# A change to a kernel

A Trainium2 kernel in Tile for eight cores. Each change is traced through the code before it is run; then its result is given, and at the end why.

## The inputs

From the reference program:

~~~python
kernel_name = 'mk_conv_preact_d2_conv_nchw256_r2_dc9fe8'
~~~

The reference program's inputs, by name, type and shape, before any split over the cores:

~~~text
x: bfloat16 [2, 128, 128, 128]
L0_conv_Wa: bfloat16 [128, 128]
L0_conv_ba: bfloat16 [128]
L0_conv_Wb: bfloat16 [128, 128]
L0_conv_bb: bfloat16 [128]
L0_conv_Wg: bfloat16 [128, 128]
L0_conv_bg: bfloat16 [128]
L0_conv_Wo: bfloat16 [128, 128]
L0_conv_bo: bfloat16 [128]
L1_conv_w_off: bfloat16 [18, 128, 3, 3]
L1_conv_b_off: bfloat16 [18]
L1_conv_w_def: bfloat16 [128, 128, 3, 3]
~~~

## The kernel

This version passes the check below.

~~~python
from concourse import bass, mybir
from concourse.kernels.custom_comms.operand import get_peer_info
from concourse.libnrt import ArmIdentity
from concourse.masks import make_identity
BF = mybir.dt.bfloat16
F32 = mybir.dt.float32
ACT = mybir.ActivationFunctionType
ALU = mybir.AluOpType
H = 128
W = 128
C = 128
CL = 16
RQ = 32
RS = RQ + 6
ZW = 138
NBX = 22
NB = 23
BYS = [(0, 3), (3, 8)]
GB = [(e - a) * NB - 1 for a, e in BYS]
GP = [(e - a) * NB + (e - a) * NB % 2 for a, e in BYS]
ZPB = NB + 1 + 128
NCLS = 24
WIN = 120
MTS = 153
RAD = 2
EPS = 1e-5
THRESH = 2.0
I32 = mybir.dt.int32
NARM = 128
PIECES = [(0, 2), (2, 4), (4, 5), (5, 6), (6, 7), (7, 8)]
PA = {ArmIdentity(k, n=NARM).logical: ArmIdentity(k, n=NARM).pa for k in range(NARM)}
def input_shard_spec():
    return {"x": (None, ("core_a", "core_b", "hbm"), None, None)}
def kernel(tc, ins, outs):
    nc = tc.nc
    x = ins["x"]
    out = outs[0]
    with (
        tc.sbuf_pool(name="const", bufs=1) as const,
        tc.sbuf_pool(name="keep", bufs=1) as keep,
        tc.psum_pool(name="psum", bufs=1) as psum,
    ):
        def ps_f(name):
            return psum.tile([128, 512], F32, name=name, tag="f", bufs=5)
        def ps_t(name):
            return psum.tile([128, 1024], BF, name=name, tag="t", bufs=3)
        stage0 = tc.sbuf_pool(name="stage0", bufs=1)
        s0 = stage0.__enter__()
        xin = s0.tile([128, 2, CL, W], BF, name="xin")
        for g in range(4):
            for b in range(2):
                nc.sync.dma_start(
                    out=xin[:, b, 4 * g:4 * g + 4, :],
                    in_=x[b, 4 * g:4 * g + 4, :, :].rearrange("c h w -> h c w"),
                )
        wts = const.tile([128, 4, 128], BF, name="wts")
        bias = const.tile([128, 3], BF, name="bias")
        bbc = const.tile([128, 128], BF, name="bbc")
        boff = const.tile([1, 18], BF, name="boff")
        w18 = s0.tile([18, C, 9], BF, name="w18")
        wdn = s0.tile([128, C, 9], BF, name="wdn")
        for i, n in enumerate(["Wa", "Wg", "Wb"]):
            nc.scalar.dma_start(out=wts[:, i, :], in_=ins["L0_conv_" + n][:, :])
        for i, n in enumerate(["ba", "bg", "bo"]):
            nc.scalar.dma_start(out=bias[:, i:i + 1], in_=ins["L0_conv_" + n][:].unsqueeze(1))
        nc.scalar.dma_start(out=bbc[:], in_=ins["L0_conv_bb"][:].partition_broadcast(128))
        nc.scalar.dma_start(out=wts[:, 3, :], in_=ins["L0_conv_Wo"][:, :])
        nc.sync.dma_start(out=w18[:], in_=ins["L1_conv_w_off"][:, :, :, :].rearrange("j c a b -> j c (a b)"))
        nc.sync.dma_start(out=boff[:], in_=ins["L1_conv_b_off"][:].unsqueeze(0))
        nc.sync.dma_start(out=wdn[:], in_=ins["L1_conv_w_def"][:, :, :, :].rearrange("o c a b -> o c (a b)"))
        ident = const.tile([128, 128], BF, name="ident")
        make_identity(nc, ident[:])
        ones = const.tile([128, 128], F32, name="ones")
        nc.vector.memset(ones[:], 1.0 / 128.0)
        warm = const.tile([128, 1], BF, name="warm")
        nc.vector.memset(warm[:], 0.0)
        nc.scalar.activation(warm[:], warm[:], ACT.Sigmoid)
        mts = [keep.tile([128, NCLS * MTS + 8], BF, name="mt%d" % i) for i in range(3)]
        nc.vector.memset(mts[0][:], 0.0)
        e0 = const.tile([128, 128], BF, name="e0")
        nc.vector.memset(e0[:], 0.0)
        nc.vector.memset(e0[0:1, :], 1.0)
        z = keep.tile([128, 40, ZW], BF, name="z")
        zp = [keep.tile([128, 24, ZPB], BF, name="zp%d" % i) for i in range(2)]
        x1c = keep.tile([128, RQ, W], BF, name="x1c")
        osb = x1c
        x1t = keep.tile([128, 3 + 2 * H + 3, CL], BF, name="x1t")
        far = const.tile([128, 2], F32, name="far")
        nc.gpsimd.memset(far[:], 0.0)
        fars = const.tile([128, 8, 2], F32, name="fars")
        dcol = const.tile([128, 5], F32, name="dcol")
        mhalf = const.tile([128, 8], F32, name="mhalf")
        nc.gpsimd.memset(mhalf[:], -0.5)
        for d in range(5):
            nc.gpsimd.memset(dcol[:, d:d + 1], float(RAD - d))
        nc.gpsimd.memset(x1t[:, 0:3, :], 0.0)
        nc.gpsimd.memset(x1t[:, 259:262, :], 0.0)
        zd = tc.dram_tile([RS, ZW, C], BF, name="zd")
        zero = s0.tile([RS, 7 * C], BF, name="zero")
        nc.gpsimd.memset(zero[:], 0.0)
        nc.gpsimd.dma_start(out=zd[:, 0:3, :].rearrange("r w c -> r (w c)"), in_=zero[:, 0:3 * C])
        nc.gpsimd.dma_start(out=zd[:, 131:ZW, :].rearrange("r w c -> r (w c)"), in_=zero[:])
        recv = s0.tile([128, 8, RS * CL], BF, name="recv")
        ssend = const.tile([128, 8, 6, 4], F32, name="ssend")
        srecv = const.tile([128, 8, 24], F32, name="srecv")
        for S in range(8):
            b, q = S // 4, S % 4
            nc.gpsimd.memset(ssend[:, S, 2, :], -1.0e30 if q == 0 else 0.0)
            nc.gpsimd.memset(ssend[:, S, 3, :], -1.0e30 if q == 3 else 0.0)
            nc.gpsimd.memset(ssend[:, S, 4, :], float(b))
            nc.gpsimd.memset(ssend[:, S, 5, :], float(RQ * q))
        emask = const.tile([128, 32], F32, name="emask")
        nc.gpsimd.tensor_copy(emask[:], ident[:, 0:32])
        expand = const.tile([128, 32, 4], F32, name="expand")
        nc.gpsimd.tensor_copy(expand[:], ident[:, 0:32].unsqueeze(2).to_broadcast([128, 32, 4]))
        stat1 = const.tile([128, 8, 2], F32, name="stat1")
        stat2 = const.tile([128, 8, 2], F32, name="stat2")
        sc1 = const.tile([128, 2, 8], F32, name="sc1")
        sc2 = const.tile([128, 2, 8], F32, name="sc2")
        with tc.sbuf_pool(name="l0", bufs=2) as l0:
            gms = {}
            def comb_a(mv, u0, n):
                me, va = mv[:, u0:u0 + n, 0], mv[:, u0:u0 + n, 1]
                sq = l0.tile([128, 8], F32, name="sq")
                nc.gpsimd.tensor_tensor(sq[:, 0:n], me, me, op=ALU.mult)
                nc.gpsimd.tensor_tensor(va, sq[:, 0:n], va, op=ALU.add)
                ps = ps_t("pst")[:].bitcast(F32)
                nc.tensor.matmul(ps[:, 0:2 * n], lhsT=ones[:], rhs=mv[:, u0:u0 + n, :].rearrange("p n s -> p (n s)"), start=True, stop=True)
                gms[0] = ps
            def comb_b(u0, n, sc, negmean):
                gm = l0.tile([128, 16], F32, name="gm")
                nc.scalar.activation(gm[:, 0:2 * n], gms[0][:, 0:2 * n], ACT.Copy)
                gv = gm[:, 0:2 * n].rearrange("p (n s) -> p n s", s=2)
                sq = l0.tile([128, 8], F32, name="sq")
                nm = l0.tile([128, 8], F32, name="nm")
                nc.gpsimd.tensor_tensor(sq[:, 0:n], gv[:, :, 0], gv[:, :, 0], op=ALU.mult)
                nc.gpsimd.tensor_tensor(sq[:, 0:n], gv[:, :, 1], sq[:, 0:n], op=ALU.subtract)
                nc.gpsimd.tensor_scalar(sq[:, 0:n], sq[:, 0:n], 0.0, EPS, op0=ALU.max, op1=ALU.add)
                ins = nc.gpsimd.tensor_tensor(sc[:, 0, u0:u0 + n], sq[:, 0:n], mhalf[:, 0:n], op=ALU.pow)
                dst = sc[:, 1, u0:u0 + n] if negmean else nm[:, 0:n]
                nc.gpsimd.tensor_scalar(dst, gv[:, :, 0], -1.0, None, op0=ALU.mult)
                if not negmean:
                    nc.gpsimd.tensor_tensor(sc[:, 1, u0:u0 + n], dst, sc[:, 0, u0:u0 + n], op=ALU.mult)
                return ins
            def xu(u):
                return xin[:, u % 2, 4 * (u // 2):4 * (u // 2) + 4, :]
            def stats1(u):
                bs = l0.tile([128, 6], F32, name="bs")
                nc.vector.bn_stats(bs[:], xu(u).rearrange("p c w -> p (c w)"))
                nc.vector.bn_aggr(stat1[:, u, :], bs[:])
            live = {}
            def stage_a(u):
                ptr = ps_t("ptr")
                for j in range(4):
                    nc.tensor.transpose(ptr[:, j * 128:(j + 1) * 128], xu(u)[:, j, :], ident[:])
                pT = l0.tile([128, 512], BF, name="pT")
                nc.vector.tensor_scalar(pT[:], ptr[:, 0:512], sc1[:, 0, u:u + 1], sc1[:, 1, u:u + 1], op0=ALU.mult, op1=ALU.add)
                live[u] = [pT]
            def stage_b(u):
                pT, = live[u]
                pa = ps_f("pa")
                nc.tensor.matmul(pa[:], lhsT=wts[:, 0, :], rhs=pT[:], start=True, stop=True)
                pb = ps_f("pb")
                for j in range(4):
                    nc.tensor.matmul(pb[:, j * 128:(j + 1) * 128], lhsT=pT[:, j * 128:(j + 1) * 128], rhs=wts[:, 2, :], start=True, stop=True)
                pg = ps_f("pg")
                nc.tensor.matmul(pg[:], lhsT=wts[:, 1, :], rhs=pT[:], start=True, stop=True)
                aT = l0.tile([128, 512], BF, name="aT")
                nc.scalar.activation(aT[:], pa[:], ACT.Identity, bias=bias[:, 0:1])
                bm = l0.tile([128, 4, 128], BF, name="bm")
                pbv = pb[:].rearrange("p (c l) -> p c l", c=4)
                if u % 2:
                    nc.scalar.activation(bm[:], pbv, ACT.Copy)
                else:
                    nc.vector.tensor_tensor(bm[:], pbv, bbc[:].unsqueeze(1).to_broadcast([128, 4, 128]), op=ALU.add)
                gT = l0.tile([128, 512], BF, name="gT")
                nc.scalar.activation(gT[:], pg[:], ACT.Sigmoid, bias=bias[:, 1:2])
                live[u] = [aT, bm, gT]
            def stage_c(u):
                aT, bm, gT = live[u]
                pab = ps_f("pab")
                if u % 2:
                    nc.tensor.matmul(pab[:], lhsT=bbc[:], rhs=aT[:], start=True, stop=False)
                for j in range(4):
                    nc.tensor.matmul(pab[:, j * 128:(j + 1) * 128], lhsT=bm[:, j, :], rhs=aT[:, j * 128:(j + 1) * 128], start=(u % 2 == 0), stop=(j == 3 or u % 2 == 0))
                m = l0.tile([128, 512], BF, name="m")
                nc.vector.tensor_tensor(m[:], pab[:], gT[:], op=ALU.mult)
                live[u] = [m]
            def stage_d(u):
                m, = live.pop(u)
                b, g = u % 2, u // 2
                po = ps_f("po")
                nc.tensor.matmul(po[:], lhsT=wts[:, 3, :], rhs=m[:], start=True, stop=False)
                for j in range(4):
                    nc.tensor.matmul(po[:, j * 128:(j + 1) * 128], lhsT=xu(u)[:, j, :], rhs=ident[:], start=False, stop=(j == 3))
                nc.scalar.activation(
                    x1t[:, 3 + 128 * b:131 + 128 * b, 4 * g:4 * g + 4].rearrange("p h c -> p c h"),
                    po[:].rearrange("p (c h) -> p c h", c=4), ACT.Identity, bias=bias[:, 2:3])
                bs2 = l0.tile([128, 6], F32, name="bs2")
                nc.vector.bn_stats(bs2[:], po[:])
                nc.vector.bn_aggr(stat2[:, u, :], bs2[:])
                nc.gpsimd.tensor_tensor(stat2[:, u, 0:1], stat2[:, u, 0:1], bias[:, 2:3], op=ALU.add)
            def fill(u0, u1):
                g0, g1 = u0 // 2, u1 // 2
                for b in range(2):
                    nc.gpsimd.tensor_copy(
                        ssend[:, 4 * b:4 * b + 4, 0:2, g0:g1],
                        sc2[:].rearrange("p s (g b) -> p b s g", b=2)[:, b, :, g0:g1].unsqueeze(1).to_broadcast([128, 4, 2, g1 - g0]))
            stats1(0)
            comb_a(stat1, 0, 1)
            stats1(1)
            comb_b(0, 1, sc1, False)
            stats1(2)
            for t in range(11):
                if t >= 2 and t - 2 < 8:
                    stage_c(t - 2)
                if t < 8:
                    stage_a(t)
                if t == 0:
                    stats1(3)
                    comb_a(stat1, 1, 3)
                    stats1(4)
                    comb_b(1, 3, sc1, False)
                    stats1(5)
                if 1 <= t < 9:
                    stage_b(t - 1)
                if t == 1:
                    stats1(6)
                    stats1(7)
                    comb_a(stat1, 4, 4)
                if t >= 3:
                    stage_d(t - 3)
                if t == 2:
                    with tc.issue_after(comb_b(4, 4, sc1, False).ins):
                        nc.gpsimd.memset(mts[1][:], 0.0)
                        nc.gpsimd.memset(mts[2][:], 0.0)
                if t == 7:
                    comb_a(stat2, 0, 4)
                    comb_b(0, 4, sc2, True)
                    fill(0, 4)
                if t == 10:
                    comb_a(stat2, 4, 4)
                    comb_b(4, 4, sc2, True)
            with tc.collective(replica_groups=[list(range(8))], shared_outs=[recv[:], srecv[:]], sems=2) as cc:
                xs = x1t[:, 0:38, :]
                src = bass.AP(tensor=xs.tensor, offset=xs.offset, ap=[list(xs.ap[0]), [32 * CL, 8], [1, RS * CL]])
                inc0 = cc.remote_dma_broadcast_einops(recv[:], src, remote_sem=cc.sems[0], rearrange="R p S f -> S p R f")
                fill(4, 8)
                inc1 = cc.remote_dma_broadcast_einops(
                    srecv[:], ssend[:].rearrange("p r h c -> p r (h c)"), remote_sem=cc.sems[1], rearrange="R p S f -> S p R f")
                woff0 = l0.tile([128, 9, 18], BF, name="woff0", bufs=1)
                pt = ps_t("pw")
                for k in range(9):
                    nc.tensor.transpose(pt[:, k * 18:(k + 1) * 18], w18[:, :, 8 - k], ident[0:18, 0:18])
                nc.scalar.activation(woff0[:].rearrange("c k j -> c (k j)"), pt[:, 0:162], ACT.Copy)
                wd0 = l0.tile([128, 9, 128], BF, name="wd0", bufs=1)
                for h in range(2):
                    pt = ps_t("pw")
                    n = 5 if h == 0 else 4
                    for k in range(n):
                        nc.tensor.transpose(pt[:, k * 128:(k + 1) * 128], wdn[:, :, h * 5 + k], ident[:])
                    nc.scalar.activation(wd0[:, h * 5:h * 5 + n, :].rearrange("c k o -> c (k o)"), pt[:, 0:n * 128], ACT.Copy)
                brow = const.tile([128, NCLS, 18], BF, name="brow")
                nc.gpsimd.memset(brow[:], 0.0)
                nc.gpsimd.memset(z[:, :, 0:3], 0.0)
                nc.gpsimd.memset(z[:, :, 131:ZW], 0.0)
                nc.gpsimd.memset(z[:, RS:40, 3:131], 0.0)
                for G in range(2):
                    nc.gpsimd.memset(zp[G][:, :, (BYS[G][1] - BYS[G][0] + 1) * NB:ZPB], 0.0)
                    nc.gpsimd.memset(zp[G][:, 0:12, 0:NB], 0.0)
                cc.wait_inc(cc.sems[0], inc0, acquire=[recv[:]])
                cc.wait_inc(cc.sems[1], inc1, acquire=[srecv[:]])
            seq = tc.manual_schedule()
            seq.__enter__()
            nc.gpsimd.tensor_copy(brow[0:1, :, :], boff[:].unsqueeze(1).to_broadcast([1, NCLS, 18]))
            rowt = s0.tile([128, RS, C], BF, name="rowt")
            ztok = s0.tile([128, RS, C], BF, name="ztok")
            rv = recv[:].rearrange("p s (h c) -> p h s c", c=CL)
            groups = [(0, 8), (8, 16), (16, 24), (24, 32), (32, RS)]
            pzs = []
            for h0, h1 in groups:
                if h0 == 16:
                    sv = srecv[:].rearrange("p s (r g) -> p r s g", g=4)
                    sm = const.tile([128, 4, 8, 4], F32, name="sm")
                    nc.vector.tensor_tensor(
                        sm[:], sv[:, 0:4, :, :], emask[:].rearrange("p (s g) -> p s g", g=4).unsqueeze(1).to_broadcast([128, 4, 8, 4]), op=ALU.mult)
                    sr = const.tile([128, 4], F32, name="sr")
                    nc.vector.tensor_reduce(sr[:], sm[:].rearrange("p r s g -> p r (s g)"), axis=mybir.AxisListType.X, op=ALU.add)
                    pst = ps_t("pst2")[:].bitcast(F32)
                    nc.tensor.matmul(pst[:, 0:4], lhsT=expand[:].rearrange("p s j -> p (s j)"), rhs=sr[:], start=True, stop=True)
                    cst = const.tile([128, 4], F32, name="cst")
                    nc.vector.tensor_copy(cst[:], pst[:, 0:4])
                    nc.vector.tensor_scalar(cst[:, 2:4], cst[:, 2:4], cst[:, 1:2], None, op0=ALU.add)
                rdst = rowt[:, h0:h1, :].rearrange("p h (s c) -> p h s c", s=8)
                if h0 >= 24:
                    nc.scalar.activation(rdst, rv[:, h0:h1, :, :], ACT.Copy)
                else:
                    nc.vector.tensor_copy(rdst, rv[:, h0:h1, :, :])
                pz = ps_f("pz")[:].bitcast(BF)
                for r in range(h0, h1):
                    nc.tensor.transpose(pz[:, (r - h0) * 128:(r - h0 + 1) * 128], rowt[:, r, :], ident[:])
                pzs.append(pz[:, 0:(h1 - h0) * 128].rearrange("p (r w) -> p r w", w=128))
            nm3 = s0.tile([128, 3, 8, 4, 4], BF, name="nm3")
            for r in range(3):
                nmv = sv[:, 1, :, :].unsqueeze(3).to_broadcast([128, 8, 4, 4])
                if r == 0:
                    nc.gpsimd.tensor_copy(nm3[:, 0, :, :, :], nmv)
                else:
                    nc.gpsimd.tensor_tensor(
                        nm3[:, r, :, :, :], nmv, sv[:, 1 + r, :, :].unsqueeze(3).to_broadcast([128, 8, 4, 4]), op=ALU.add)
            nmv = nm3[:].rearrange("p r s g j -> p r (s g j)")
            def zrows(gi, eng):
                r0, r1 = groups[gi]
                for a, e, col in ((r0, min(r1, 3), 2), (max(r0, 3), min(r1, 35), 1), (max(r0, 35), r1, 3)):
                    if a >= e:
                        continue
                    dst, src = z[:, a:e, 3:131], pzs[gi][:, a - r0:e - r0, :]
                    if eng == "a":
                        nc.scalar.activation(dst, src, ACT.Relu, bias=cst[:, col:col + 1])
                    else:
                        nc.vector.tensor_scalar(dst, src, cst[:, col:col + 1], 0.0, op0=ALU.add, op1=ALU.max)
            def resid(gi, eng):
                r0, r1 = groups[gi]
                a, e = max(r0, 3), min(r1, 35)
                dst, src = x1c[:, a - 3:e - 3, :], pzs[gi][:, a - r0:e - r0, :]
                if eng == "a":
                    nc.scalar.activation(dst, src, ACT.Copy)
                else:
                    nc.vector.tensor_copy(dst, src)
            def tokens(r0, r1, eng):
                for a, e, row in ((r0, min(r1, 3), 1), (max(r0, 3), min(r1, 35), 0), (max(r0, 35), r1, 2)):
                    if a < e:
                        nc.vector.tensor_tensor(
                            ztok[:, a:e, :], rowt[:, a:e, :], nmv[:, row, :].unsqueeze(1).to_broadcast([128, e - a, C]), op=ALU.add)
                if eng == "a":
                    nc.scalar.activation(ztok[:, r0:r1, :], ztok[:, r0:r1, :], ACT.Relu)
                else:
                    nc.vector.tensor_scalar(ztok[:, r0:r1, :], ztok[:, r0:r1, :], 0.0, None, op0=ALU.max)
                nc.sync.dma_start(out=zd[r0:r1, 3:131, :].rearrange("r w c -> w r c"), in_=ztok[:, r0:r1, :])
            zt = z[:, 0:1, 0:1]
            def zview(row, ap):
                return bass.AP(tensor=zt.tensor, offset=zt.offset + row, ap=[list(zt.ap[0])] + ap)
            def phase_copy(G, yph, eng):
                b0, b1 = BYS[G][0] + (yph < 2), BYS[G][1] + 1
                n = b1 - b0
                j0 = (b0 - BYS[G][0]) * NB
                dst = zp[G][:, yph * 6:yph * 6 + 6, j0:j0 + n * NB].rearrange("p x (y j) -> p x y j", j=NB)
                src = zview((4 * b0 + yph) * ZW, [[1, 6], [4 * ZW, n], [6, NB]])
                if eng == "a":
                    nc.scalar.activation(dst, src, ACT.Copy)
                elif eng == "v":
                    nc.vector.tensor_copy(dst, src)
                else:
                    nc.gpsimd.tensor_copy(dst, src)
            woff = const.tile([128, 9, 18], BF, name="woff")
            wd = const.tile([128, 9, 128], BF, name="wd")
            zrows(0, "v")
            zrows(1, "a")
            zrows(2, "v")
            nc.vector.tensor_scalar(woff[:], woff0[:], cst[:, 0:1], None, op0=ALU.mult)
            for yph, eng in ((2, "a"), (3, "v"), (0, "a"), (1, "v")):
                phase_copy(0, yph, eng)
            zrows(3, "a")
            zrows(4, "v")
            for yph in (2, 3, 0, 1):
                phase_copy(1, yph, "g")
            tokens(0, 14, "v")
            resid(0, "a")
            resid(1, "a")
            tokens(14, RS, "v")
            nc.gpsimd.tensor_scalar(wd[:], wd0[:], cst[:, 0:1], None, op0=ALU.mult)
            for gi in range(2, 5):
                resid(gi, "a")
        stage0.__exit__(None, None, None)
        with tc.sbuf_pool(name="l1", bufs=2, reuse_waits="tile") as l1:
            msb = [l1.tile([WIN, 216, GP[i]], BF, name="msb%d" % i, bufs=1) for i in range(2)]
            hats = [None, None]
            pos = [None, None]
            def offsets(G):
                po = ps_f("poff")
                pos[G] = po
                nc.tensor.matmul(po[:, 0:432], lhsT=e0[:], rhs=brow[:].rearrange("p c j -> p (c j)"), start=True, stop=False)
                pv = po[:, 0:432].rearrange("p (y x j) -> p y x j", y=4, x=6)
                for ry in range(-1, 5):
                    for rx in range(-1, 7):
                        y0, y1 = max(ry - 1, 0), min(ry + 1, 3) + 1
                        x0, x1 = max(rx - 1, 0), min(rx + 1, 5) + 1
                        wv = woff[:].rearrange("c (a b) j -> c a b j", a=3)[:, y0 - ry + 1:y1 - ry + 1, x0 - rx + 1:x1 - rx + 1, :]
                        sy, sx = 3 + ry, 3 + rx
                        st = (sy // 4) * NB + sx // 6
                        lhs = zp[G][:, (sy % 4) * 6 + sx % 6, st:st + 128]
                        nc.tensor.matmul(pv[:, y0:y1, x0:x1, :], lhsT=lhs, rhs=wv, start=False, stop=(ry == 4 and rx == 6))
            tts = {}
            def make_hat(G, d):
                if d == 0:
                    tts[G] = l1.tile([128, 5, 432], F32, name="tt", tag="S")
                    hats[G] = l1.tile([128, 5, NCLS, 9, 2], BF, name="hat")
                tt = tts[G]
                hv = hats[G][:].rearrange("p d c k a -> p d (c k a)")
                nc.scalar.activation(tt[:, d, :], pos[G][:, 0:432], ACT.Abs, bias=dcol[:, d:d + 1])
                nc.vector.tensor_scalar(hv[:, d, :], tt[:, d, :], 1.0, -1.0, op0=ALU.min, op1=ALU.add)
            def far_max(G):
                nc.vector.tensor_reduce(far[0:GB[G], G:G + 1], tts[G][0:GB[G], RAD, :], axis=mybir.AxisListType.X, op=ALU.max)
            def products(G, k, eng):
                hat = hats[G]
                mt = mts[k % 3]
                gb = GB[G]
                hv = hat[0:gb, :, :, k, :].rearrange("p d c a -> p c d a")
                hy = hv[:, :, :, 0:1].to_broadcast([gb, NCLS, 5, 5])
                hx = hv[:, :, :, 1].unsqueeze(2).to_broadcast([gb, NCLS, 5, 5])
                d0 = mt[0:gb, 26:27]
                o = bass.AP(tensor=d0.tensor, offset=d0.offset, ap=[list(d0.ap[0]), [MTS, NCLS], [12, 5], [1, 5]])
                eng.tensor_tensor(o, hy, hx, op=ALU.mult)
            def mt_group(G, k, h, eng):
                ky, kx = k // 3, k % 3
                off = (2 - ky) * 12 + 2 - kx
                mt = mts[k % 3]
                gb, gp = GB[G], GP[G]
                ptr = ps_t("pm")
                for i in range(8):
                    c = 8 * h + i
                    st = 26 + c * MTS - ((c // 6 + 2) * 12 + c % 6 + 2) + off
                    nc.tensor.transpose(ptr[:, i * gp:i * gp + gb], mt[:, st:st + 128], ident[:, 0:gb])
                c0 = k * NCLS + 8 * h
                dst = msb[G][:, c0:c0 + 8, 0:gb]
                src = ptr[0:WIN, 0:8 * gp].rearrange("p (c b) -> p c b", c=8)[:, :, 0:gb]
                if eng == "a":
                    nc.scalar.activation(dst, src, ACT.Copy)
                else:
                    nc.vector.tensor_copy(dst, src)
            xws = {}
            def window(by):
                xw = l1.tile([WIN, NBX, 128], BF, name="xw", bufs=5)
                for r in range(10):
                    zs = zd[4 * by + r:4 * by + r + 1, 0:12, :]
                    src = bass.AP(tensor=zs.tensor, offset=zs.offset, ap=[[C, 12], [6 * C, NBX], [1, C]])
                    nc.sync.dma_start(out=xw[12 * r:12 * r + 12, :, :], in_=src)
                xws[by] = xw
            Ss = {}
            def samp(by, bx, eng):
                G = 0 if by < BYS[0][1] else 1
                byl = by - BYS[G][0]
                if bx == 0:
                    Ss[by] = l1.tile([128, 36, 132], BF, name="S", tag="S")
                sp = ps_f("sp")
                for i in range(2):
                    nc.tensor.matmul(sp[:, i * 216:(i + 1) * 216], lhsT=xws[by][:, bx + i, :],
                                     rhs=msb[G][:, :, byl * NB + bx + i], start=True, stop=True)
                src = sp[:, 0:432].rearrange("p (i m x) -> p m i x", i=2, x=6)
                dst = Ss[by][:, :, 6 * bx:6 * bx + 12].rearrange("p m (i x) -> p m i x", i=2)
                if eng == "a":
                    nc.scalar.activation(dst, src, ACT.Copy)
                else:
                    nc.vector.tensor_copy(dst, src)
            def wdef(by):
                pw = ps_f("pwd")
                for k in range(9):
                    nc.tensor.matmul(pw[:], lhsT=wd[:, k, :], rhs=Ss[by][:, 4 * k:4 * k + 4, 0:128], start=(k == 0), stop=(k == 8))
                nc.vector.tensor_tensor(
                    osb[:, 4 * by:4 * by + 4, :], pw[:].rearrange("p (y x) -> p y x", y=4), x1c[:, 4 * by:4 * by + 4, :], op=ALU.add)
            stg = [tc.dram_tile([8, 128, 4 * (p1 - p0) * W], BF, name="stg%d" % i) for i, (p0, p1) in enumerate(PIECES)]
            outv = out[:, :, :, :].rearrange("b o (q r) w -> b q o r w", q=4)
            with tc.collective(replica_groups=[list(range(8))], shared_outs=[s[:, :, :] for s in stg] + [fars[:]], sems=len(PIECES) + 1) as cc:
                def ship(i):
                    p0, p1 = PIECES[i]
                    r0, r1 = 4 * p0, 4 * p1
                    for arm in tc.SwitchCoreId(engines=[mybir.EngineType.Pool, mybir.EngineType.SP], n=NARM):
                        rank = arm.logical % 8
                        base = arm.logical - rank
                        src = osb[:, r0:r1, :].rearrange("p r w -> p (r w)")
                        if rank:
                            peer = get_peer_info(PA[arm.logical], PA[base])
                            cc.remote_dma(stg[i][rank, :, :], src, remote_sem=cc.sems[i], pid=peer.peer_pid,
                                          routing_id=peer.peer_routing_id, dma_engine_mask=peer.peer_dma_mask)
                        else:
                            if i == 0:
                                cc.wait_entry_barrier(synchronizes=[])
                            inc = sum(bin(get_peer_info(PA[base + r], PA[base]).peer_dma_mask).count("1") for r in range(1, 8))
                            cc.wait_inc(cc.sems[i], inc, acquire=[stg[i][:, :, :]])
                            nc.sync.dma_start(out=outv[0, 0, :, r0:r1, :].rearrange("o r w -> o (r w)"), in_=src)
                            nc.sync.dma_start(out=outv[0, 1:4, :, r0:r1, :].rearrange("q o r w -> q o (r w)"), in_=stg[i][1:4, :, :])
                            nc.sync.dma_start(out=outv[1, :, :, r0:r1, :].rearrange("q o r w -> q o (r w)"), in_=stg[i][4:8, :, :])
                for by in range(5):
                    window(by)
                offsets(0)
                for d in range(5):
                    make_hat(0, d)
                for k in range(3):
                    products(0, k, nc.gpsimd if k % 2 else nc.vector)
                offsets(1)
                for k in range(9):
                    for h in range(3):
                        mt_group(0, k, h, "v" if (3 * k + h) % 2 else "a")
                    if k + 3 < 9:
                        products(0, k + 3, nc.gpsimd if k % 2 == 0 else nc.vector)
                    if k == 3:
                        far_max(0)
                    if 4 <= k:
                        make_hat(1, k - 4)
                for k in range(3):
                    products(1, k, nc.vector if k == 0 else nc.gpsimd)
                fill = []
                for k in range(9):
                    fill += [lambda k=k, h=h: mt_group(1, k, h, "v") for h in range(3)]
                    if k + 3 < 9:
                        fill += [lambda k=k: products(1, k + 3, nc.gpsimd)]
                n = NBX // 2
                done = 0
                for by in range(9):
                    for i in range(n):
                        if by < 8:
                            samp(by, 2 * i, ("v" if i % 4 == 3 else "a") if by < 3 else ("va"[i % 2]))
                        want = min(len(fill), max(0, by * n + i - 3) * len(fill) // (3 * n - 6))
                        while done < want:
                            fill[done]()
                            done += 1
                        if i == 2 and by >= 1:
                            wdef(by - 1)
                            for j, (p0, p1) in enumerate(PIECES):
                                if p1 == by:
                                    ship(j)
                    if by < 3:
                        window(by + 5)
                    if by == 2:
                        far_max(1)
                        inc = cc.remote_dma_broadcast_einops(
                            fars[:], far[:], remote_sem=cc.sems[len(PIECES)], repeat="R p f -> S p R f")
                    if by == 5:
                        cc.wait_inc(cc.sems[len(PIECES)], inc, acquire=[fars[:]])
                        fm = const.tile([128, 2], F32, name="fm")
                        nc.vector.tensor_reduce(fm[:, 0:1], fars[:].rearrange("p r g -> p (r g)"), axis=mybir.AxisListType.X, op=ALU.max)
                        nc.vector.tensor_scalar(fm[:, 1:2], fm[:, 0:1], THRESH, None, op0=ALU.is_gt)
                    if by == 6:
                        pf = ps_f("pf")
                        nc.tensor.matmul(pf[:, 0:1], lhsT=ones[:], rhs=fm[:, 1:2], start=True, stop=True)
                        flag = const.tile([128, 1], I32, name="flag")
                        nc.vector.tensor_scalar(flag[:], pf[:, 0:1], 0.0, None, op0=ALU.is_gt)
                seq.__exit__(None, None, None)
        trip = nc.values_load(flag[0:1, 0:1], min_val=0, max_val=1)
        with tc.If(trip > 0):
            with tc.sbuf_pool(name="fb", bufs=1) as fb:
                xg = tc.dram_tile([8, 128, (6 + 2 * H) * CL], BF, name="xg")
                tok = tc.dram_tile([2 * H * W, C], BF, name="tok")
                og = tc.dram_tile([8, 128, RQ * W], BF, name="og")
                with tc.collective(replica_groups=[list(range(8))], shared_outs=[xg[:, :, :]], sems=1) as cc:
                    inc = cc.remote_dma_broadcast_einops(
                        xg[:, :, :], x1t[:].rearrange("p h c -> p (h c)"), remote_sem=cc.sems[0], repeat="R p f -> S R p f")
                    cc.wait_inc(cc.sems[0], inc, acquire=[xg[:, :, :]])
                nmf = fb.tile([128, 8, 4, 4], F32, name="nmf")
                nc.vector.tensor_copy(nmf[:], srecv[:].rearrange("p s (r g) -> p r s g", g=4)[:, 1, :, :].unsqueeze(3).to_broadcast([128, 8, 4, 4]))
                nmr = nmf[:].rearrange("p s g j -> p (s g j)")
                tokv = tok[:, :].rearrange("(r w) c -> w r c", w=W)
                for ch in range(16):
                    r0 = 16 * ch
                    t1 = fb.tile([128, 8, 16 * CL], BF, name="t1", bufs=2)
                    nc.sync.dma_start(out=t1[:], in_=xg[:, :, (3 + r0) * CL:(19 + r0) * CL].rearrange("r p f -> p r f"))
                    t2 = fb.tile([128, 16, C], BF, name="t2", bufs=2)
                    nc.vector.tensor_copy(t2[:].rearrange("p h (s c) -> p h s c", s=8), t1[:].rearrange("p s (h c) -> p h s c", c=CL))
                    t3 = fb.tile([128, 16, C], BF, name="t3", bufs=2)
                    nc.vector.tensor_tensor(t3[:], t2[:], nmr.unsqueeze(1).to_broadcast([128, 16, C]), op=ALU.add)
                    nc.vector.tensor_scalar(t3[:], t3[:], 0.0, None, op0=ALU.max)
                    nc.sync.dma_start(out=tokv[:, r0:r0 + 16, :], in_=t3[:])
                off = fb.tile([128, 2, RQ, 9], F32, name="off")
                for y in range(RQ):
                    po = ps_f("po2")
                    nc.tensor.matmul(po[:, 0:18], lhsT=e0[:], rhs=brow[:, 0, :], start=True, stop=False)
                    for k in range(9):
                        ky, kx = k // 3, k % 3
                        nc.tensor.matmul(po[:, 0:18], lhsT=z[:, 2 + y + ky, 2 + kx:130 + kx], rhs=woff[:, 8 - k, :], start=False, stop=(k == 8))
                    nc.vector.tensor_copy(off[:, :, y, :], po[:, 0:18].rearrange("p (k a) -> p a k", a=2))
                def flat(t):
                    return t[:].rearrange("p a y k -> p (a y k)")
                def ft(name, dt=F32):
                    return fb.tile([128, 2, RQ, 9], dt, name=name)
                bi, base = ft("bi", I32), ft("base")
                nc.gpsimd.iota(bi[:, 0, :, :].rearrange("p y (i j) -> p y i j", i=3), pattern=[[1, RQ], [1, 3], [0, 3]], base=-1, channel_multiplier=0)
                nc.gpsimd.iota(bi[:, 1, :, :].rearrange("p y (i j) -> p y i j", i=3), pattern=[[0, RQ], [0, 3], [1, 3]], base=-1, channel_multiplier=1)
                nc.vector.tensor_copy(flat(base), flat(bi))
                nc.vector.tensor_scalar(base[:, 0, :, :], base[:, 0, :, :], srecv[:, 0, 20:21], None, op0=ALU.add)
                pos, fl, gt, fr = ft("pos"), ft("fl"), ft("gt"), ft("fr")
                nc.vector.tensor_tensor(flat(pos), flat(off), flat(base), op=ALU.add)
                nc.vector.tensor_scalar(flat(pos), flat(pos), -200.0, 400.0, op0=ALU.max, op1=ALU.min)
                nc.vector.tensor_copy(flat(bi), flat(pos))
                nc.vector.tensor_copy(flat(fl), flat(bi))
                nc.vector.tensor_tensor(flat(gt), flat(fl), flat(pos), op=ALU.is_gt)
                nc.vector.tensor_tensor(flat(fl), flat(fl), flat(gt), op=ALU.subtract)
                nc.vector.tensor_tensor(flat(fr), flat(pos), flat(fl), op=ALU.subtract)
                wgt, idx, inr = [], [], []
                for c in range(2):
                    ic, wc, nr, v = ft("ic%d" % c), ft("wc%d" % c), ft("nr%d" % c), ft("v%d" % c)
                    nc.vector.tensor_scalar(flat(ic), flat(fl), float(c), None, op0=ALU.add)
                    if c:
                        nc.vector.tensor_copy(flat(wc), flat(fr))
                    else:
                        nc.vector.tensor_scalar(flat(wc), flat(fr), -1.0, 1.0, op0=ALU.mult, op1=ALU.add)
                    for lo_, hi_, src, dst in ((0.0, 127.0, ic, wc), (-float(RAD), float(RAD), None, nr)):
                        if src is None:
                            src = v
                            nc.vector.tensor_tensor(flat(v), flat(ic), flat(base), op=ALU.subtract)
                            nc.vector.tensor_scalar(flat(dst), flat(src), lo_, None, op0=ALU.is_ge)
                        else:
                            nc.vector.tensor_scalar(flat(gt), flat(src), lo_, None, op0=ALU.is_ge)
                            nc.vector.tensor_tensor(flat(dst), flat(dst), flat(gt), op=ALU.mult)
                        nc.vector.tensor_scalar(flat(gt), flat(src), hi_, None, op0=ALU.is_le)
                        nc.vector.tensor_tensor(flat(dst), flat(dst), flat(gt), op=ALU.mult)
                    nc.vector.tensor_scalar(flat(ic), flat(ic), 0.0, 127.0, op0=ALU.max, op1=ALU.min)
                    wgt.append(wc)
                    idx.append(ic)
                    inr.append(nr)
                cw = fb.tile([128, 4, RQ, 9], F32, name="cw")
                ci = fb.tile([128, 4, RQ, 9], I32, name="ci")
                cf = fb.tile([128, RQ, 9], F32, name="cf")
                bof = fb.tile([128, 1], F32, name="bof")
                nc.vector.tensor_scalar(bof[:], srecv[:, 0, 16:17], float(H * W), None, op0=ALU.mult)
                for cy in range(2):
                    for cx in range(2):
                        c = 2 * cy + cx
                        nc.vector.tensor_tensor(cf[:], inr[cy][:, 0, :, :], inr[cx][:, 1, :, :], op=ALU.mult)
                        nc.vector.tensor_scalar(cf[:], cf[:], -1.0, 1.0, op0=ALU.mult, op1=ALU.add)
                        nc.vector.tensor_tensor(cw[:, c, :, :], wgt[cy][:, 0, :, :], wgt[cx][:, 1, :, :], op=ALU.mult)
                        nc.vector.tensor_tensor(cw[:, c, :, :], cw[:, c, :, :], cf[:], op=ALU.mult)
                        nc.vector.scalar_tensor_tensor(cf[:], idx[cy][:, 0, :, :], float(W), idx[cx][:, 1, :, :], op0=ALU.mult, op1=ALU.add)
                        nc.vector.tensor_scalar(cf[:], cf[:], bof[:, 0:1], None, op0=ALU.add)
                        nc.vector.tensor_copy(ci[:, c, :, :], cf[:])
                for y in range(RQ):
                    acc = fb.tile([128, 9, C], F32, name="acc", bufs=2)
                    nc.vector.memset(acc[:], 0.0)
                    for k in range(9):
                        for c in range(4):
                            gat = fb.tile([128, C], BF, name="gat", bufs=4)
                            nc.gpsimd.indirect_dma_start(
                                out=gat[:], out_offset=None, in_=tok[:, :],
                                in_offset=bass.IndirectOffsetOnAxis(ap=ci[:, c, y, k:k + 1], axis=0))
                            nc.vector.scalar_tensor_tensor(acc[:, k, :], gat[:], cw[:, c, y, k:k + 1], acc[:, k, :], op0=ALU.mult, op1=ALU.add)
                    accb = fb.tile([128, 9, C], BF, name="accb", bufs=2)
                    nc.vector.tensor_copy(accb[:], acc[:])
                    accT = fb.tile([128, 9, W], BF, name="accT", bufs=2)
                    for k0, k1 in ((0, 8), (8, 9)):
                        pt = ps_t("pt2")
                        for k in range(k0, k1):
                            nc.tensor.transpose(pt[:, (k - k0) * 128:(k - k0 + 1) * 128], accb[:, k, :], ident[:])
                        nc.vector.tensor_copy(accT[:, k0:k1, :].rearrange("p k w -> p (k w)"), pt[:, 0:(k1 - k0) * 128])
                    pw = ps_f("pw2")
                    for k in range(9):
                        nc.tensor.matmul(pw[:, 0:W], lhsT=wd[:, k, :], rhs=accT[:, k, :], start=(k == 0), stop=(k == 8))
                    nc.vector.tensor_tensor(osb[:, y, :], pw[:, 0:W], osb[:, y, :], op=ALU.add)
                with tc.collective(replica_groups=[list(range(8))], shared_outs=[og[:, :, :]], sems=1) as cc:
                    inc = cc.remote_dma_broadcast_einops(
                        og[:, :, :], osb[:].rearrange("p r w -> p (r w)"), remote_sem=cc.sems[0], repeat="R p f -> S R p f")
                    cc.wait_inc(cc.sems[0], inc, acquire=[og[:, :, :]])
                for b in range(2):
                    nc.sync.dma_start(out=out[b, :, :, :].rearrange("o (q r) w -> q o (r w)", q=4), in_=og[4 * b:4 * b + 4, :, :])
~~~

## The check

Each version is built for the chip and then run in the instruction-level simulator with its race detector on. The run must end, and the outputs must be finite and agree with the reference within bounds. A version can fail by a data race, a semaphore race, a deadlock, NaN or inf, wrong values, a read of memory that it has not written, or a refusal by the build. The simulator fills memory that was never written with NaN and refuses most reads of bytes that still belong to an earlier tile. Tile gives a tile its slot at its first write; tiles of one tag take their slots in the order in which the code first writes them, while other ready work may be reordered; a deadlock over slots is found when the kernel is built.

## Change 1, to the kernel above

~~~diff
--- before.py
+++ after.py
@@ -27,6 +27,7 @@
 THRESH = 2.0
 I32 = mybir.dt.int32
 NARM = 128
+XS = 84
 PIECES = [(0, 2), (2, 4), (4, 5), (5, 6), (6, 7), (7, 8)]
 PA = {ArmIdentity(k, n=NARM).logical: ArmIdentity(k, n=NARM).pa for k in range(NARM)}
 def input_shard_spec():
@@ -452,12 +453,16 @@
                     nc.scalar.activation(dst, src, ACT.Copy)
                 else:
                     nc.vector.tensor_copy(dst, src)
-            def wdef(by):
-                pw = ps_f("pwd")
-                for k in range(9):
-                    nc.tensor.matmul(pw[:], lhsT=wd[:, k, :], rhs=Ss[by][:, 4 * k:4 * k + 4, 0:128], start=(k == 0), stop=(k == 8))
-                nc.vector.tensor_tensor(
-                    osb[:, 4 * by:4 * by + 4, :], pw[:].rearrange("p (y x) -> p y x", y=4), x1c[:, 4 * by:4 * by + 4, :], op=ALU.add)
+            pws = {}
+            def wdef(by, k, x0=0, x1=W):
+                if k == 0:
+                    pws[by, x0] = ps_f("pwd")
+                n = x1 - x0
+                pw = pws[by, x0][:, 0:4 * n]
+                nc.tensor.matmul(pw, lhsT=wd[:, k, :], rhs=Ss[by][:, 4 * k:4 * k + 4, x0:x1], start=(k == 0), stop=(k == 8))
+                if k == 8:
+                    o = osb[:, 4 * by:4 * by + 4, x0:x1]
+                    nc.vector.tensor_tensor(o, pw.rearrange("p (y x) -> p y x", y=4), x1c[:, 4 * by:4 * by + 4, x0:x1], op=ALU.add)
             stg = [tc.dram_tile([8, 128, 4 * (p1 - p0) * W], BF, name="stg%d" % i) for i, (p0, p1) in enumerate(PIECES)]
             outv = out[:, :, :, :].rearrange("b o (q r) w -> b q o r w", q=4)
             with tc.collective(replica_groups=[list(range(8))], shared_outs=[s[:, :, :] for s in stg] + [fars[:]], sems=len(PIECES) + 1) as cc:
@@ -506,19 +511,36 @@
                         fill += [lambda k=k: products(1, k + 3, nc.gpsimd)]
                 n = NBX // 2
                 done = 0
-                for by in range(9):
+                def ship_after(by):
+                    for j, (p0, p1) in enumerate(PIECES):
+                        if p1 == by + 1:
+                            ship(j)
+                for by in range(8):
                     for i in range(n):
-                        if by < 8:
-                            samp(by, 2 * i, ("v" if i % 4 == 3 else "a") if by < 3 else ("va"[i % 2]))
+                        samp(by, 2 * i, ("v" if i % 4 == 3 else "a") if by < 3 else ("va"[i % 2]))
                         want = min(len(fill), max(0, by * n + i - 3) * len(fill) // (3 * n - 6))
                         while done < want:
                             fill[done]()
                             done += 1
-                        if i == 2 and by >= 1:
-                            wdef(by - 1)
-                            for j, (p0, p1) in enumerate(PIECES):
-                                if p1 == by:
-                                    ship(j)
+                        if by == 7:
+                            for k in range(2 * i - 2, 2 * i):
+                                if 0 <= k < 9:
+                                    wdef(6, k)
+                            if i == 6:
+                                ship_after(6)
+                            if i == 9:
+                                for k in range(3):
+                                    wdef(7, k, 0, XS)
+                        elif by >= 1 and i >= 2:
+                            wdef(by - 1, i - 2)
+                    if by == 7:
+                        for k in range(3, 9):
+                            wdef(7, k, 0, XS)
+                        for k in range(9):
+                            wdef(7, k, XS, W)
+                        ship_after(7)
+                    elif by >= 1:
+                        ship_after(by - 1)
                     if by < 3:
                         window(by + 5)
                     if by == 2:
~~~

### Trace

1. Hunks in order.
 - `XS = 84`: a column split of the last row block.
 - `wdef(by, k, x0, x1)`: one matmul per call. The `pwd` tile (tag "f", 5 banks) is taken at k=0 and kept in `pws`. The add into `osb` runs at k=8.
 - Main loop: eight trips instead of nine. `wdef(by-1)` is spread over i=2..10, and for by=7 over i=1..5. `wdef(7)` is split at column 84. `ship` moves into `ship_after`.
 - Touched: tag "f", tag "S" (2 slots in `l1`), `osb`/`x1c`, and the position of `ship`.

2. Are all nine taps issued once? For by=1..6, `elif by >= 1 and i >= 2: wdef(by - 1, i - 2)` gives k=0 at i=2, k=4 at i=6 and k=8 at i=10. For by=7, `range(2*i-2, 2*i)` gives i=0: -2,-1 (skipped); i=1: 0,1; i=4: 6,7; i=5: 8 (9 skipped). Each accumulation therefore has one start at k=0 and one stop at k=8.

3. Does the split of block 7 read unwritten S columns? `samp` writes `6*bx:6*bx+12` with bx=2i, so columns 12i..12i+11. Columns 0:84 are complete after i=6, and k=0..2 runs at i=9. The part 84:128 runs after i=10, which writes 120..131. Every column read was written earlier in the code.

4. Shapes. The left part has n=84, so `pw` is 336 fp32 columns and the rhs is [128,4,84]. The right part has n=44, so 176 columns. Both fit one 512-column bank. The two halves are separate tiles, so one start does not clear the other's bits. The Trainium skill says a first matmul clears bits over its whole bank; an open `pwd` shares its bank with no `sp`. The add has one PSUM input and one SBUF input, and `osb` is `x1c` at identical addresses, as before. These operands are legal.

5. Does a shipment precede its rows? `ship_after(by-1)` ships j when p1 == by. At by=2 that is piece 0, rows 0..7, after `wdef(1, 8)`. At by=7, i=6, `ship_after(6)` ships piece 4 after `wdef(6, 8)` at i=5. `ship_after(7)` ships piece 5 after both halves. All six go in index order, so the entry-barrier wait for i == 0 still comes first. Semaphore counts are unchanged.

6. Does the `pwd` tile, now long open, starve tag "f"? It holds one of five banks from i=2 to i=10, and the `sp` tiles rotate through four. If slots come from the free ones, `sp` continues as long as its copies into `Ss` run. That makes the copies the condition to test.

7. Can the copies run? They write `Ss[by]`, tag "S", two slots, shared with `tts`: `l1.tile([128, 5, 432], F32, name="tt", tag="S")`. The first writes come in the order tt0, tt1, S0, S1, S2.
 - tt0 is last read by `far_max(0)` at k == 3, so S0 takes its slot.
 - tt1 is last read by `far_max(1)`, which the code places at the end of by == 2.
 - S1 is first written at by=1, i=0. The slots then hold S0 and tt1. One must be released first, either by the last `wdef(0)` matmul or by `far_max(1)`.

8. Before the change, with each engine's instructions in code order: `samp(1,0)`, `(1,2)` and `(1,4)` are copies on ACT, since i=0,1,2 are not 3 mod 4. ACT stalls on S1's slot. PE writes three `sp` banks, then `pwd`, four of five in all, and runs all nine `wdef(0)` matmuls at i=2. S0 is released and ACT proceeds. S2 repeats this at by=2 through `wdef(1)`, and `far_max(1)` then frees tt1. That order closes without moving `far_max(1)`.

9. After the change, in the same order at by=1:
 - i=0: `sp` bank 1, and the ACT copy stalls on S1's slot.
 - i=1: bank 2. i=2: bank 3, then `wdef(0, 0)` takes bank 4.
 - i=3: `sp` takes bank 5; its copy on DVE also writes S1. `wdef(0, 1)` runs.
 - i=4: `sp` needs a sixth bank. The four open `sp` tiles wait for copies into S1, and `pwd` waits for k=2..8.
 - `wdef(0, 2)` comes after that `sp` on PE, so S0 is not released. `far_max(1)` is behind the S1 copies on DVE.

 The cycle is S1 copy → S0 release → `wdef(0, 8)` → `sp(1, i=4)` → an "f" bank → S1 copy.

10. Could reordering break it? `far_max(1)` reads only tt1, complete after `make_hat(1, 4)`, and writes `far`. It is ready long before by=1. If ready work may pass blocked work on DVE, it runs early, tt1 is released and S1 gets its slot. Later S tiles then find a slot, since `wdef(by-1, 8)` precedes `samp(by+1, 0)` in the code. However, this region lies between `seq = tc.manual_schedule()` and `seq.__exit__`, whose name points to the written order being kept. Its definition is not printed, and the Trainium skill does not say. The old code fits both readings, so its passing decides nothing.

11. Other places. By by=3, `far_max(1)` has run even in code order. S3 takes tt1's slot and S4 takes S2's after `wdef(2, 8)` at by=3, i=10. The cycle is therefore confined to by=1 and by=2. `pf` at by == 6 is taken after `wdef(5, 8)`, with four other banks rotating.

12. Weighing. Values, indices, bank widths and shipments close. The one fault is the slot cycle of step 9, between tag "S" at two slots and tag "f" at five. It is certain if each engine keeps the written order, and absent if `far_max(1)` may be hoisted. Because the region is manually scheduled, the forecast leans to a deadlock over slots found at build. A pass remains quite possible through step 10.

Verdict before the run: it deadlocks (chance of passing: 42 in 100).

### Result

The version deadlocked.

~~~text
concourse.bass_interp.DeadlockException: Deadlock detected!
Tile S_1382 (needed by I-1386, InstActivation from kernel.py::453) is waiting for a slot of tag 'S' (without tag= or offset=, a tile's tag is its name) of pool 'l1' (bufs=2); all of that tag's slots are held by S_1264, tt_1128.
Tile sp_1443 (needed by I-1444, InstMatmult from kernel.py::448) is waiting for a slot of tag 'f' of pool 'psum' (bufs=5); all of that tag's slots are held by pwd_1426, sp_1383, sp_1397, sp_1421, sp_1428.
Tile xw_1551 (needed by I-1552, InstDMACopy from kernel.py::438) is waiting for a slot of tag 'xw' (without tag= or offset=, a tile's tag is its name) of pool 'l1' (bufs=5); all of that tag's slots are held by xw_1371, xw_813, xw_824, xw_835, xw_846.
If the tiles on a line above must be live at the same time, raise bufs= for their tag or give some of them another tag.
Core 0, ins I-1400, InstActivation from kernel.py::453 deadlocked waiting for instruction I-1386, InstActivation from kernel.py::453 to start in instruction I-1400
Core 0, ins I-1424, InstActivation from kernel.py::453 deadlocked waiting for instruction I-1400, InstActivation from kernel.py::453 to start in instruction I-1424
Core 0, ins I-1441, InstTensorCopy from kernel.py::431 deadlocked waiting for instruction I-1431, InstTensorCopy from kernel.py::455 to start in instruction I-1441
Core 0, ins I-1445, InstMatmult from kernel.py::448 deadlocked waiting for instruction I-1444, InstMatmult from kernel.py::448 to start in instruction I-1445
Core 0, ins I-1446, InstActivation from kernel.py::453 deadlocked waiting for instruction I-1445, InstMatmult from kernel.py::448 to complete in instruction I-1446
Core 0, ins I-1446, InstActivation from kernel.py::453 deadlocked waiting for instruction I-1444, InstMatmult from kernel.py::448 to complete in instruction I-1446
Core 0, ins I-1448, InstMatmult from kernel.py::424 deadlocked waiting for instruction I-1445, InstMatmult from kernel.py::448 to start in instruction I-1448
[cut]
~~~

## Trying a fix

Step 9 found it: S_1382 is S1, blocked by S_1264 (S0) and tt_1128 (tt1); pwd_1426 and four sp tiles hold tag "f", so sp_1443 waits. Running far_max(1) directly after make_hat(1, 4) frees tt1 while keeping the spread wdef calls.

~~~diff
--- before.py
+++ after.py
@@ -503,4 +503,5 @@
                     if 4 <= k:
                         make_hat(1, k - 4)
+                far_max(1)
                 for k in range(3):
                     products(1, k, nc.vector if k == 0 else nc.gpsimd)
@@ -545,5 +546,4 @@
                         window(by + 5)
                     if by == 2:
-                        far_max(1)
                         inc = cc.remote_dma_broadcast_einops(
                             fars[:], far[:], remote_sem=cc.sems[len(PIECES)], repeat="R p f -> S p R f")
~~~

S1 takes the slot of tt1 before by=1, and each later S tile waits for a wdef(by - 1, 8) already issued on PE. One open pwd leaves four banks for sp. The far broadcast still follows both maxima, and no tile or count is added. The remaining risk is a fault hidden behind the deadlock, in the split last block or the moved shipments; recounting both finds none. Chance of passing: 91 in 100.

The patched version passed the check.

The run confirms that the cycle found in step 9 is gone and that no later fault fails the check; the patched version was not run on a chip. One sentence of the try is loose: S1 takes the slot of tt1 at its own first write, at by=1, and not before it. What comes before by=1 in the written order is the release by `far_max(1)`. The patch cures the fault for the check and keeps the spread `wdef` calls. It gives up only the late place of `far_max(1)`, which now stands ahead of `products(1, 0)` and the S copies on VectorE. A separate tag for `tt` is another place to mend, with its space untested.

## Why change 1 failed

The check's own rule decides this together with the written order inside this scheduled region. Tiles of one tag are first written in code order, and each needs a released slot; the rule alone would let the ready `far_max(1)` be moved forward, but it was not. A release must therefore not stand behind work that waits for it. Before the change, all nine `wdef(0)` matmuls were issued at i=2, before the `sp` tiles ran out of banks, so S0 was released even though tt1 was still held.

On a chip. The build stops while the instructions are being ordered, so no program exists and nothing reaches a chip.

The trace in hindsight. Step 9 decided it: its holders and waiters for tags "S" and "f" are those of the message. Step 7 supplied the slot order. The third waiter, xw_1551, is a consequence: it is `window(6)`, written at the end of by=1, and it needs the slot of window 1, which the stalled `samp(1, ...)` calls still read.

Step 10 left one doubt, resting on the unprinted `tc.manual_schedule()`: whether `far_max(1)` might be hoisted. The first result answers it for this build, since tt1 still held its slot when S1 waited. Step 12 had only leaned on the name of that call.

The patched version passed with `far_max(1)` written before the loop. That supports step 12's finding that values, indices, bank widths and shipments close.

To carry over. When an accumulation that used to run in one burst is spread across a loop, find which tile slots its last matmul releases, and count the PSUM tiles requested before that point while the copies that need those slots are stalled. Include any other tile, such as `tt` here, that shares the tag and is read late.
